# Moving the node-chunk checks to the end of each five-group step, and handing the one-hot matrices to TensorE in five parts per window

A Trainium2 kernel in raw Bass, reviewed for correctness before it was run.

## The reference

~~~python
import numpy as np
import jax
import jax.numpy as jnp
def _softmax(x, axis=-1):
    return jax.nn.softmax(x, axis=axis)
def _gelu(x):
    return jax.nn.gelu(x, approximate=True)
def _silu(x):
    return jax.nn.silu(x)
def _sigmoid(x):
    return jax.nn.sigmoid(x)
def _layernorm(x, axis=-1, eps=1e-05):
    m = jnp.mean(x, axis=axis, keepdims=True)
    v = jnp.var(x, axis=axis, keepdims=True)
    return (x - m) / jnp.sqrt(v + eps)
def _scatter_add(tgt, idx, src, axis=0):
    return tgt.at[idx].add(src)
def _segment_sum(src, seg, n):
    return jax.ops.segment_sum(src, seg, n)
kernel_name = 'mk_gnn_resnorm_d2_gnn_r8_38cfb3'
def setup_inputs(seed: int=0):
    np.random.seed(seed)
    _w = jnp.asarray
    def _rec_inputs():
        import jax
        import jax.numpy as jnp
        _gk = jax.random.key(seed)
        x = -0.0005121 + 1.001 * jax.random.normal(jax.random.fold_in(_gk, 1), (12500, 64), jnp.float32)
        src = jax.random.randint(jax.random.fold_in(_gk, 2), (400000,), 0, 12500, jnp.int32)
        dst = jax.random.randint(jax.random.fold_in(_gk, 3), (400000,), 0, 12500, jnp.int32)
        _o = jnp.argsort(dst, stable=True)
        src = src[_o]
        dst = dst[_o]
        edge_attr_64 = -9.77346e-05 + 0.999888 * jax.random.normal(jax.random.fold_in(_gk, 12), (400000, 64), jnp.float32)
        edge_type_8 = jax.random.randint(jax.random.fold_in(_gk, 13), (400000,), 0, 8, jnp.int32)
        edge_weight = jax.random.uniform(jax.random.fold_in(_gk, 14), (400000,), jnp.float32, 0.0, 1)
        return (x, src, dst, edge_attr_64, edge_type_8, edge_weight)
    x, src, dst, edge_attr_64, edge_type_8, edge_weight = _rec_inputs()
    def _L0_gnn_setup():
        import jax, jax.numpy as jnp
        import numpy as np
        N = 6250
        E = 100000
        H = 64
        R = 2
        def _gru_cell(x, h, w_ih, b_ih, w_hh, b_hh):
            gi = x @ w_ih.T + b_ih
            gh = h @ w_hh.T + b_hh
            i_r, i_z, i_n = jnp.split(gi, 3, axis=1)
            h_r, h_z, h_n = jnp.split(gh, 3, axis=1)
            r = jax.nn.sigmoid(i_r + h_r)
            z = jax.nn.sigmoid(i_z + h_z)
            n = jnp.tanh(i_n + r * h_n)
            return (1.0 - z) * n + z * h
        key = jax.random.key(seed)
        ks = jax.random.split(key, 10)
        s = 1.0 / np.sqrt(H)
        return {'hv': jax.random.normal(ks[0], (N, H), jnp.float32), 'he': jax.random.normal(ks[1], (E, H), jnp.float32), 'src': jax.random.randint(ks[2], (E,), 0, N, jnp.int32), 'dst': jax.random.randint(ks[3], (E,), 0, N, jnp.int32), 'w_msg': jax.random.uniform(ks[4], (R, 2 * H, 3 * H), jnp.float32, -s, s), 'b_msg': jax.random.uniform(ks[5], (R, 2 * H), jnp.float32, -s, s), 'w_ih': jax.random.uniform(ks[6], (R, 3 * H, 2 * H), jnp.float32, -s, s), 'w_hh': jax.random.uniform(ks[7], (R, 3 * H, H), jnp.float32, -s, s), 'b_ih': jax.random.uniform(ks[8], (R, 3 * H), jnp.float32, -s, s), 'b_hh': jax.random.uniform(ks[9], (R, 3 * H), jnp.float32, -s, s)}
    _L0_gnn_all = _L0_gnn_setup()
    _L0_gnn_in = {k: v for k, v in _L0_gnn_all.items() if k in ('w_msg', 'b_msg', 'w_ih', 'w_hh', 'b_ih', 'b_hh')}
    del _L0_gnn_all
    def _L1_gnn_setup():
        import jax, jax.numpy as jnp
        import numpy as np
        N_NODES = 12500
        N_EDGES = 400000
        N_RELS = 8
        F_IN = 64
        F_OUT = 64
        key = jax.random.key(seed)
        k1, k2, k3, k4, k5, k6 = jax.random.split(key, 6)
        X = jax.random.normal(k1, (N_NODES, F_IN), dtype=jnp.float32)
        W = jax.random.normal(k2, (N_RELS, F_IN, F_OUT), dtype=jnp.float32) * 0.1
        A = jax.random.uniform(k3, (N_EDGES,), dtype=jnp.float32)
        src = jax.random.randint(k4, (N_EDGES,), 0, N_NODES, dtype=jnp.int32)
        dst = jax.random.randint(k5, (N_EDGES,), 0, N_NODES, dtype=jnp.int32)
        etype = jax.random.randint(k6, (N_EDGES,), 0, N_RELS, dtype=jnp.int32)
        return {'X': X, 'W': W, 'A': A, 'src': src, 'dst': dst, 'etype': etype}
    _L1_gnn_all = _L1_gnn_setup()
    _L1_gnn_in = {k: v for k, v in _L1_gnn_all.items() if k in ('W',)}
    del _L1_gnn_all
    return {'x': x, 'src': src, 'dst': dst, 'edge_attr_64': edge_attr_64, 'edge_type_8': edge_type_8, 'edge_weight': edge_weight, 'L0_gnn_w_msg': _L0_gnn_in['w_msg'], 'L0_gnn_b_msg': _L0_gnn_in['b_msg'], 'L0_gnn_w_ih': _L0_gnn_in['w_ih'], 'L0_gnn_w_hh': _L0_gnn_in['w_hh'], 'L0_gnn_b_ih': _L0_gnn_in['b_ih'], 'L0_gnn_b_hh': _L0_gnn_in['b_hh'], 'L1_gnn_W': _L1_gnn_in['W']}
def reference(x, src, dst, edge_attr_64, edge_type_8, edge_weight, L0_gnn_w_msg, L0_gnn_b_msg, L0_gnn_w_ih, L0_gnn_w_hh, L0_gnn_b_ih, L0_gnn_b_hh, L1_gnn_W):
    import jax
    import jax.numpy as jnp
    def _L0_gnn_ref(hv, he, src, dst, w_msg, b_msg, w_ih, w_hh, b_ih, b_hh):
        import jax, jax.numpy as jnp
        import numpy as np
        N = 6250
        E = 100000
        H = 64
        R = 2
        def _gru_cell(x, h, w_ih, b_ih, w_hh, b_hh):
            gi = x @ w_ih.T + b_ih
            gh = h @ w_hh.T + b_hh
            i_r, i_z, i_n = jnp.split(gi, 3, axis=1)
            h_r, h_z, h_n = jnp.split(gh, 3, axis=1)
            r = jax.nn.sigmoid(i_r + h_r)
            z = jax.nn.sigmoid(i_z + h_z)
            n = jnp.tanh(i_n + r * h_n)
            return (1.0 - z) * n + z * h
        n_nodes = hv.shape[0]
        for t in range(R):
            msg_in = jnp.concatenate([hv[dst], hv[src], he], axis=1)
            e_act = msg_in @ w_msg[t].T + b_msg[t]
            a = jax.ops.segment_sum(e_act, dst, num_segments=n_nodes)
            hv = _gru_cell(a, hv, w_ih[t], b_ih[t], w_hh[t], b_hh[t])
        return hv
    def _L1_gnn_ref(X, W, A, src, dst, etype):
        import jax, jax.numpy as jnp
        import numpy as np
        N_NODES = 12500
        N_EDGES = 400000
        N_RELS = 8
        F_IN = 64
        F_OUT = 64
        XW = jnp.einsum('nf,rfo->rno', X, W)
        msg = XW[etype, src] * A[:, None]
        Y = jax.ops.segment_sum(msg, dst, num_segments=X.shape[0])
        return Y
    x = _layernorm(x + _L0_gnn_ref(x, edge_attr_64, src, dst, L0_gnn_w_msg, L0_gnn_b_msg, L0_gnn_w_ih, L0_gnn_w_hh, L0_gnn_b_ih, L0_gnn_b_hh), axis=-1)
    x = _layernorm(x + _L1_gnn_ref(x, L1_gnn_W, edge_weight, src, dst, edge_type_8), axis=-1)
    return x
_drawn_inputs = setup_inputs
def setup_inputs(seed=0):
    import zlib
    import numpy as np
    out = dict(_drawn_inputs(seed))
    spreads = {}
    factors = {'L0_gnn_b_ih': 2.925, 'L0_gnn_b_hh': 3.268}
    for name, (base, spread) in spreads.items():
        noise = np.random.default_rng([zlib.crc32(name.encode()), seed]).standard_normal(out[name].shape)
        drawn = base * np.exp(spread * noise) if base else spread * noise
        out[name] = jnp.asarray(drawn.astype(out[name].dtype))
    for name, factor in factors.items():
        out[name] = (out[name] * factor).astype(out[name].dtype)
    return out
~~~

## The kernel before

This version passed the check below.

~~~python
from contextlib import ExitStack
import concourse.bass as bass
from concourse import mybir
F32 = mybir.dt.float32
I32 = mybir.dt.int32
ALU = mybir.AluOpType
ACT = mybir.ActivationFunctionType
AX = mybir.AxisListType
P = 128
G = 25
SLOTS = 5
CHECK = 2
W = 66
C = 500
CP, CJ = 125, 4
PAD = 512
EPS = 1e-5
def gnn_program(nc, x, xT, src, dst, etype, eweight, he, w_edge, w_dst, w_node, w_a, w_sel, w_rel, out):
    N, H = x.shape
    E = he.shape[0]
    ROUNDS = w_edge.shape[1]
    RELS = w_rel.shape[1] // H
    NG = E // (P * G)
    ITERS = NG // SLOTS
    CHUNKS = N // C
    NW = N + P
    PASSES = ROUNDS + 1
    K_NODE = H + 3
    assert NG * P * G == E and ITERS * SLOTS == NG and CHUNKS * C == N and H == 64 and CP * CJ == C
    he_v = he.rearrange("(g p t) f -> g p (t f)", p=P, t=G)
    x_v = x.rearrange("(c p j) f -> c p (j f)", p=CP, j=CJ)
    out_v = out.rearrange("(c p j) f -> c p (j f)", p=CP, j=CJ)
    hv_d = nc.dram_tensor("hv_d", [N, H], F32).ap()
    y_d = nc.dram_tensor("y_d", [N, H], F32).ap()
    xw_d = nc.dram_tensor("xw_d", [N * RELS, H], F32).ap()
    relidx_d = nc.dram_tensor("relidx_d", [P, NG * G], I32).ap()
    hv_v = hv_d.rearrange("(c p j) f -> c p (j f)", p=CP, j=CJ)
    y_v = y_d.rearrange("(c p j) f -> c p (j f)", p=CP, j=CJ)
    xw_v = xw_d.rearrange("(c p j r) f -> c p (j r f)", p=CP, j=CJ, r=RELS)
    ctx = ExitStack()
    with ctx:
        def sb(name, shape, dt=F32):
            return ctx.enter_context(nc.sbuf_tensor(name, shape, dt))
        def ps(name):
            return ctx.enter_context(nc.psum_tensor(name, [P, PAD], F32))
        def sem(name):
            return ctx.enter_context(nc.semaphore(name))
        sums = sb("sums", [P, NW])
        nodes = sb("nodes", [K_NODE, NW])
        srcidx = sb("srcidx", [P, NG * G], I32)
        dstrel = sb("dstrel", [P, NG, G])
        msg = sb("msg", [P, SLOTS, G, W])
        edge_area = sb("edge_area", [P, 2 * G * H])
        he_t = edge_area[:, :].rearrange("p (a f) -> p a f", a=2)
        ewt = edge_area[:, 0:NG * G]
        onehot = sb("onehot", [P, G, P])
        idx_now = sb("idx_now", [P, SLOTS, G], I32)
        dst_now = sb("dst_now", [P, G])
        ewt_now = sb("ewt_now", [P, G])
        iota = sb("iota", [P, P])
        ident = sb("ident", [P, P])
        ones = sb("ones", [P, P])
        lim = sb("lim", [P, 2, NG])
        limT = sb("limT", [NG, 2])
        diag = sb("diag", [NG, 2, NG])
        plan = sb("plan", [P, 3, NG], I32)
        wedge = sb("wedge", [P, ROUNDS, P])
        wdst = sb("wdst", [H + 1, ROUNDS, P])
        wnode = sb("wnode", [K_NODE, ROUNDS, 2 * P])
        wa = sb("wa", [P, ROUNDS, 2 * P])
        wsel = sb("wsel", [K_NODE, H + 1])
        wrel = sb("wrel", [H, RELS * H])
        eps = sb("eps", [P, 1])
        mean = sb("mean", [P, CJ])
        var = sb("var", [P, CJ])
        std = sb("std", [P, CJ])
        ready = sb("ready", [P, ITERS + 3], I32)
        limits = sb("limits", [P, CHUNKS])
        least = sb("least", [P, ITERS])
        dh, a_t, r_t, z_t, t_t = [sb(n, [P, C])[:, :] for n in ("dh", "a_t", "r_t", "z_t", "t_t")]
        n_t, hn_t = a_t, r_t
        nm = sb("nm", [P, CJ * H])[:, :]
        xw_t = edge_area[:, 0:CJ * RELS * H]
        o = CJ * RELS * H
        yT_t = edge_area[:, o:o + C]
        x_t = edge_area[:, o + C:o + C + CJ * H]
        sq = edge_area[:, o + C + CJ * H:o + C + 2 * CJ * H]
        assert o + C + 2 * CJ * H <= 2 * G * H and NG * G <= 2 * G * H
        yf_t, xf_t, rows_t, sqf = dh, a_t[:, 0:CJ * H], r_t[:, 0:CJ * H], z_t[:, 0:CJ * H]
        relf = sums[:, 0:NG * G]
        relidx = sums[:, NG * G:2 * NG * G].bitcast(I32)
        type_t = sums[:, 2 * NG * G:3 * NG * G].bitcast(I32)
        dsti = sums[:, 3 * NG * G:4 * NG * G].bitcast(I32)
        passed = sums[:, 0:ITERS * CHUNKS].rearrange("p (i c) -> p i c", c=CHUNKS)
        later = onehot[:, :, :].rearrange("p a b -> p (a b)")[:, 0:ITERS * NG].rearrange("p (i g) -> p i g", g=NG)
        pS, pH, pD, pA, pR, pN, pT, pI = [ps(n) for n in ("pS", "pH", "pD", "pA", "pR", "pN", "pT", "pI")]
        pY = pT
        numbers = pI[:, 0:P]
        pX = [pD, pA, pR, pN]
        const_in = sem("const_in")
        nodes_in = sem("nodes_in")
        src_in = sem("src_in")
        dst_in = sem("dst_in")
        type_in = sem("type_in")
        iota_made = sem("iota_made")
        memory_set = sem("memory_set")
        lims_found = sem("lims_found")
        lims_turned = sem("lims_turned")
        diag_made = sem("diag_made")
        lims_spread = sem("lims_spread")
        plan_made = sem("plan_made")
        dve_step = sem("dve_step")
        relidx_made = sem("relidx_made")
        relidx_out = sem("relidx_out")
        relidx_in = sem("relidx_in")
        ewt_in = sem("ewt_in")
        masks_made = sem("masks_made")
        he_in = [sem(f"he_in{n}") for n in range(2)]
        idx_staged = sem("idx_staged")
        gathered = [sem(f"gathered{n}") for n in range(SLOTS)]
        slot_free = [sem(f"slot_free{n}") for n in range(PASSES)]
        onehots_ready = [sem(f"onehots_ready{n}") for n in range(PASSES)]
        window_summed = [sem(f"window_summed{n}") for n in range(PASSES)]
        pass_done = sem("pass_done")
        check_due = sem("check_due")
        deg_spread = sem("deg_spread")
        dh_made = sem("dh_made")
        a_made = sem("a_made")
        a_copied = sem("a_copied")
        gates_made = sem("gates_made")
        rz_made = sem("rz_made")
        n_arg_made = sem("n_arg_made")
        n_made = sem("n_made")
        hn_made = sem("hn_made")
        hv_kept = sem("hv_kept")
        hn_turned = sem("hn_turned")
        rows_made = sem("rows_made")
        rows_out = sem("rows_out")
        x_in = sem("x_in")
        var_made = sem("var_made")
        std_made = sem("std_made")
        y_made = sem("y_made")
        y_turned = sem("y_turned")
        yT_made = sem("yT_made")
        y_out = sem("y_out")
        xw_made = sem("xw_made")
        xw_by_act = sem("xw_by_act")
        xw_by_dve = sem("xw_by_dve")
        xw_out = sem("xw_out")
        y_in = sem("y_in")
        sums_copied = sem("sums_copied")
        sums_turned = sem("sums_turned")
        var2_made = sem("var2_made")
        std2_made = sem("std2_made")
        fin_made = sem("fin_made")
        fin_out = sem("fin_out")
        wait_over = sem("wait_over")
        def cols(c):
            return bass.ds(c * C, C)
        def ready_chunks(eng, check, chunk):
            low = eng.value_load(ready[0:1, bass.ds(check, 1)], min_val=0, max_val=CHUNKS)
            high = eng.value_load(ready[0:1, bass.ds(check + 1, 1)], min_val=0, max_val=CHUNKS)
            with eng.If(low < high):
                with eng.Fori(low, high) as c:
                    chunk(nc.s_assert_within(c, min_val=0, max_val=CHUNKS - 1))
                eng.sem_inc(wait_over, 1)
        block = ctx.enter_context(nc.Block())
        @block.sync
        def _(sp):
            sp.dma_start(srcidx[:, :], src).then_inc(src_in, 16)
            sp.dma_start(dsti, dst).then_inc(dst_in, 16)
            sp.dma_start(wedge[:, :, :], w_edge).then_inc(const_in, 16)
            sp.dma_start(wdst[:, :, :], w_dst).then_inc(const_in, 16)
            sp.dma_start(wnode[:, :, :], w_node).then_inc(const_in, 16)
            sp.dma_start(wa[:, :, :], w_a).then_inc(const_in, 16)
            sp.dma_start(wsel[:, :], w_sel).then_inc(const_in, 16)
            sp.dma_start(wrel[:, :], w_rel).then_inc(const_in, 16)
            sp.dma_start(type_t, etype).then_inc(type_in, 16)
            sp.dma_start(nodes[0:H, 0:N], xT).then_inc(nodes_in, 16)
            sp.wait_ge(relidx_made, 1)
            sp.dma_start(relidx_d, relidx).then_inc(relidx_out, 16)
            with sp.Fori(0, ITERS) as i:
                for s in range(SLOTS):
                    sp.wait_ge(slot_free[0], i * SLOTS + (SLOTS, SLOTS, SLOTS + 1, SLOTS + 2, SLOTS + 3)[s])
                    sp.sem_inc(wait_over, 1)
                    sp.dma_start(he_t[:, s % 2, :],
                                 he_v[bass.ds(i * SLOTS + s, 1), :, :].rearrange("a p f -> p (a f)"))\
                      .then_inc(he_in[s % 2], 16)
            sp.wait_ge(idx_staged, ROUNDS * NG)
            sp.wait_ge(relidx_out, 16)
            sp.dma_start(srcidx[:, :], relidx_d).then_inc(relidx_in, 16)
            sp.wait_ge(pass_done, ROUNDS)
            sp.wait_ge(xw_out, 16 * CHUNKS)
            sp.dma_start(ewt, eweight).then_inc(ewt_in, 16)
            sp.wait_ge(fin_out, 16 * CHUNKS)
        @block.gpsimd
        def _(pool):
            pool.iota(iota[:, :], [[1, P]], base=0, channel_multiplier=0,
                      allow_small_or_imprecise_dtypes=True).then_inc(iota_made, 1)
            pool.memset(ident[:, :], 0.0).then_inc(iota_made, 1)
            pool.wait_ge(iota_made, 2)
            pool.affine_select(out=ident[:, :], in_=ident[:, :], compare_op=ALU.not_equal, fill=1.0,
                               base=0, pattern=[[-1, P]], channel_multiplier=1).then_inc(iota_made, 1)
            pool.memset(ones[:, :], 1.0).then_inc(iota_made, 1)
            pool.memset(later, 0.0).then_inc(masks_made, 1)
            pool.iota(limits[:, :], [[C, CHUNKS]], base=C, channel_multiplier=0,
                      allow_small_or_imprecise_dtypes=True).then_inc(masks_made, 1)
            pool.wait_ge(masks_made, 2)
            pool.affine_select(out=later, in_=later, compare_op=ALU.is_ge, fill=float(N), base=-CHECK,
                               pattern=[[-SLOTS, ITERS], [1, NG]], channel_multiplier=0).then_inc(masks_made, 1)
            for p in range(PASSES):
                table = (x, hv_d, xw_d)[p]
                if p > 0:
                    pool.wait_ge(xw_out if p == ROUNDS else rows_out, 16 * CHUNKS)
                with pool.Fori(0, ITERS) as i:
                    for s in range(SLOTS):
                        pool.wait_ge(idx_staged, i * SLOTS + (p * NG + s + 1))
                        pool.sem_inc(wait_over, 1)
                        pool.wait_ge(slot_free[p], i * SLOTS + (s + 1))
                        pool.sem_inc(wait_over, 1)
                        for t in range(G):
                            pool.indirect_dma_start(
                                msg[:, s, t, 0:H], None, table,
                                bass.IndirectOffsetOnAxis(idx_now[:, s, t:t + 1], 0)).then_inc(gathered[s], 16)
        @block.scalar
        def _(act):
            for p in range(PASSES):
                n = p * CHUNKS
                last = p == ROUNDS - 1
                def gru_chunk(c):
                    if last:
                        act.dma_start(x_t[0:CP, :], x_v[bass.ds(c, 1), :, :].rearrange("a p f -> p (a f)"))\
                           .then_inc(x_in, 16)
                    act.wait_ge(a_made, c + (n + 1))
                    nc.scalar.copy(a_t, pA[:, 0:C]).then_inc(a_copied, 1)
                    act.wait_ge(gates_made, c + (n + 1))
                    nc.scalar.activation(r_t[0:H, :], pR[0:H, 0:C], ACT.Sigmoid).then_inc(rz_made, 1)
                    nc.scalar.activation(z_t[0:H, :], pR[H:2 * H, 0:C], ACT.Sigmoid).then_inc(rz_made, 1)
                    act.wait_ge(n_arg_made, c + (n + 1))
                    nc.scalar.activation(n_t[0:H, :], t_t[0:H, :], ACT.Tanh).then_inc(n_made, 1)
                    if not last:
                        act.wait_ge(hn_made, c + (n + 1))
                        nc.scalar.copy(nodes[0:H, cols(c)], hn_t[0:H, :]).then_inc(hv_kept, 1)
                        act.wait_ge(rows_made, c + (n + 1))
                        act.dma_start(hv_v[bass.ds(c, 1), :, :].rearrange("a p f -> p (a f)"), nm[0:CP, :])\
                           .then_inc(rows_out, 16)
                        act.wait_ge(rows_out, c * 16 + (16 * n + 16))
                        return
                    act.wait_ge(var_made, c + 1)
                    nc.scalar.activation(std[0:CP, :], var[0:CP, :], ACT.Sqrt, scale=1.0 / H,
                                         bias=eps[0:CP, :]).then_inc(std_made, 1)
                    act.wait_ge(y_made, c + 1)
                    act.dma_start(y_v[bass.ds(c, 1), :, :].rearrange("a p f -> p (a f)"), nm[0:CP, :])\
                       .then_inc(y_out, 16)
                    act.wait_ge(y_turned, c + 1)
                    nc.scalar.copy(yT_t[0:H, :], pY[0:H, 0:C]).then_inc(yT_made, 1)
                    for j in (0, 1):
                        act.wait_ge(xw_made, c * CJ + (j + 1))
                        nc.scalar.copy(xw_t[0:CP, j * PAD:(j + 1) * PAD], pX[j][0:CP, :]).then_inc(xw_by_act, 1)
                    act.wait_ge(xw_by_act, c * 2 + 2)
                    act.sem_inc(wait_over, 1)
                    act.wait_ge(xw_by_dve, c * 2 + 2)
                    act.dma_start(xw_v[bass.ds(c, 1), :, :].rearrange("a p f -> p (a f)"), xw_t[0:CP, :])\
                       .then_inc(xw_out, 16)
                    act.wait_ge(y_out, c * 16 + 16)
                    act.sem_inc(wait_over, 1)
                    act.wait_ge(xw_out, c * 16 + 16)
                def final_chunk(c):
                    act.dma_start(xf_t[0:CP, :], y_v[bass.ds(c, 1), :, :].rearrange("a p f -> p (a f)"))\
                       .then_inc(y_in, 16)
                    nc.scalar.copy(yf_t[0:H, :], sums[0:H, cols(c)]).then_inc(sums_copied, 1)
                    act.wait_ge(var2_made, c + 1)
                    nc.scalar.activation(std[0:CP, :], var[0:CP, :], ACT.Sqrt, scale=1.0 / H,
                                         bias=eps[0:CP, :]).then_inc(std2_made, 1)
                    act.wait_ge(fin_made, c + 1)
                    act.dma_start(out_v[bass.ds(c, 1), :, :].rearrange("a p f -> p (a f)"), nm[0:CP, :])\
                       .then_inc(fin_out, 16)
                    act.wait_ge(fin_out, c * 16 + 16)
                def chunk(c):
                    (final_chunk if p == ROUNDS else gru_chunk)(c)
                    act.sem_inc(wait_over, 1)
                if p == 0:
                    act.wait_ge(src_in, 16)
                if p == ROUNDS:
                    act.wait_ge(relidx_in, 16)
                with act.Fori(0, ITERS) as i:
                    for s in range(SLOTS):
                        act.wait_ge(slot_free[p], i * SLOTS + (s + 1))
                        nc.scalar.copy(idx_now[:, s, :], srcidx[:, bass.ds((i * SLOTS + s) * G, G)])\
                          .then_inc(idx_staged, 1)
                        if s == CHECK - 1:
                            if p == 0:
                                act.wait_ge(plan_made, 6)
                            if p == ROUNDS:
                                act.wait_ge(check_due, i + p * (ITERS + 1))
                                act.sem_inc(wait_over, 1)
                            ready_chunks(act, i, chunk)
                act.wait_ge(check_due, p * (ITERS + 1) + ITERS)
                ready_chunks(act, ITERS, chunk)
                act.wait_ge(check_due, (p + 1) * (ITERS + 1))
                ready_chunks(act, ITERS + 1, chunk)
        @block.tensor
        def _(pe):
            pe.wait_ge(iota_made, 4)
            pe.wait_ge(lims_found, 2)
            nc.tensor.transpose(pS[0:NG, 0:P], lim[:, 0, :], ident[:, :]).then_inc(lims_turned, 1)
            nc.tensor.transpose(pS[0:NG, P:2 * P], lim[:, 1, :], ident[:, :]).then_inc(lims_turned, 1)
            pe.wait_ge(diag_made, 2)
            nc.tensor.matmul(pH[:, 0:2 * NG], ones[0:NG, :], diag[:, :, :].rearrange("p a b -> p (a b)"),
                             start=True, stop=True).then_inc(lims_spread, 1)
            pe.wait_ge(plan_made, 6)
            pe.wait_ge(memory_set, 5)
            pe.wait_ge(const_in, 16 * 6)
            pe.wait_ge(nodes_in, 16)
            for p in range(PASSES):
                n = p * CHUNKS
                last = p == ROUNDS - 1
                def gru_chunk(c):
                    nc.tensor.matmul(pD[0:H + 1, 0:C], wsel[:, :], nodes[:, cols(c)], start=True, stop=True)\
                      .then_inc(deg_spread, 1)
                    nc.tensor.matmul(pA[:, 0:C], wedge[:, p, :], sums[:, cols(c)], start=True, stop=False)
                    nc.tensor.matmul(pR[:, 0:C], wnode[:, p, 0:P], nodes[:, cols(c)], start=True, stop=False)
                    nc.tensor.matmul(pN[:, 0:C], wnode[:, p, P:2 * P], nodes[:, cols(c)], start=True, stop=False)
                    pe.wait_ge(dh_made, c + (n + 1))
                    nc.tensor.matmul(pA[:, 0:C], wdst[:, p, :], dh[0:H + 1, :], start=False, stop=True)\
                      .then_inc(a_made, 1)
                    pe.wait_ge(a_copied, c + (n + 1))
                    nc.tensor.matmul(pR[:, 0:C], wa[:, p, 0:P], a_t, start=False, stop=True)
                    nc.tensor.matmul(pN[:, 0:C], wa[:, p, P:2 * P], a_t, start=False, stop=True)\
                      .then_inc(gates_made, 1)
                    pe.wait_ge(hn_made, c + (n + 1))
                    pe.sem_inc(wait_over, 1)
                    hn_rows = hn_t[0:H, :].rearrange("f (p j) -> f j p", j=CJ)
                    for j in range(CJ):
                        turned = nc.tensor.transpose(pT[0:CP, j * H:(j + 1) * H], hn_rows[:, j, :], ident[0:H, 0:H])
                    turned.then_inc(hn_turned, 1)
                    if not last:
                        return
                    pe.wait_ge(y_made, c + 1)
                    pe.sem_inc(wait_over, 1)
                    for j in range(CJ):
                        turned = nc.tensor.transpose(pY[0:H, j * CP:(j + 1) * CP], nm[0:CP, j * H:(j + 1) * H],
                                                     ident[0:CP, 0:CP])
                    turned.then_inc(y_turned, 1)
                    pe.wait_ge(yT_made, c + 1)
                    pe.sem_inc(wait_over, 1)
                    for j in range(CJ):
                        nc.tensor.matmul(pX[j][0:CP, :], yT_t[0:H, j * CP:(j + 1) * CP], wrel[:, :],
                                         start=True, stop=True).then_inc(xw_made, 1)
                    pe.wait_ge(xw_by_act, c * 2 + 2)
                    pe.sem_inc(wait_over, 1)
                    pe.wait_ge(xw_by_dve, c * 2 + 2)
                    pe.sem_inc(wait_over, 1)
                def final_chunk(c):
                    pe.wait_ge(sums_copied, c + 1)
                    pe.sem_inc(wait_over, 1)
                    y_rows = yf_t[0:H, :].rearrange("f (p j) -> f j p", j=CJ)
                    for j in range(CJ):
                        turned = nc.tensor.transpose(pT[0:CP, j * H:(j + 1) * H], y_rows[:, j, :], ident[0:H, 0:H])
                    turned.then_inc(sums_turned, 1)
                chunk = final_chunk if p == ROUNDS else gru_chunk
                features = H + 1 if p == 0 else H
                with pe.Fori(0, ITERS) as i:
                    for s in range(SLOTS):
                        g = i * SLOTS + s
                        windows = pe.value_load(plan[0:1, 1, bass.ds(g, 1)], min_val=1, max_val=P)
                        before = pe.value_load(plan[0:1, 2, bass.ds(g, 1)], min_val=0, max_val=NG * P)
                        pe.wait_ge(gathered[s], i * (16 * G) + (p * 16 * G * ITERS + 16 * G))
                        pe.sem_inc(wait_over, 1)
                        if p == 0:
                            pe.wait_ge(he_in[s % 2], i * (48 if s % 2 == 0 else 32) + 16 * (s // 2 + 1))
                            pe.sem_inc(wait_over, 1)
                        with pe.Fori(0, windows) as w:
                            pe.wait_ge(onehots_ready[p], before + w + 1)
                            pe.sem_inc(wait_over, 1)
                            for t in range(G):
                                done = nc.tensor.matmul(pS[0:features, 0:P], msg[:, s, t, 0:features], onehot[:, t, :],
                                                        start=t == 0, stop=t == G - 1)
                            if p == 0:
                                for t in range(G):
                                    done = nc.tensor.matmul(pH[H:2 * H, 0:P], he_t[:, s % 2, t * H:(t + 1) * H],
                                                            onehot[:, t, :], start=t == 0, stop=t == G - 1)
                            done.then_inc(window_summed[p], 1)
                        if s == CHECK - 1:
                            pe.wait_ge(check_due, i + (p * (ITERS + 1) + 1))
                            pe.sem_inc(wait_over, 1)
                            ready_chunks(pe, i + 1, chunk)
                pe.wait_ge(check_due, (p + 1) * (ITERS + 1))
                ready_chunks(pe, ITERS + 1, chunk)
        @block.vector
        def _(dve):
            steps = 0
            def chained(instruction):
                nonlocal steps
                steps += 1
                instruction.then_inc(dve_step, 1)
                dve.wait_ge(dve_step, steps)
            nc.vector.memset(msg[:, :, :, H:H + 1], 1.0).then_inc(slot_free[0], SLOTS)
            chained(nc.vector.memset(nodes[H:K_NODE, :], 1.0))
            nc.vector.memset(nodes[H:H + 1, :], 0.0).then_inc(memory_set, 1)
            nc.vector.memset(eps[:, :], EPS).then_inc(memory_set, 1)
            dve.wait_ge(iota_made, 4)
            nc.vector.tensor_copy(numbers, iota[:, :])
            dve.wait_ge(dst_in, 16)
            chained(nc.vector.tensor_copy(dstrel[:, :, :].rearrange("p a b -> p (a b)"), dsti))
            nc.vector.tensor_reduce(lim[:, 0, :], dstrel[:, :, :], axis=AX.X, op=ALU.max).then_inc(lims_found, 1)
            nc.vector.tensor_reduce(lim[:, 1, :], dstrel[:, :, :], axis=AX.X, op=ALU.min, negate=True)\
              .then_inc(lims_found, 1)
            dve.wait_ge(src_in, 16)
            chained(nc.vector.tensor_scalar(relf, srcidx[:, :], float(RELS), None, op0=ALU.mult))
            dve.wait_ge(type_in, 16)
            nc.vector.tensor_tensor(relidx, relf, type_t, op=ALU.add).then_inc(relidx_made, 1)
            dve.wait_ge(lims_turned, 2)
            chained(nc.vector.tensor_reduce(limT[:, :], pS[0:NG, 0:2 * P].rearrange("p (a b) -> p a b", a=2),
                                            axis=AX.X, op=ALU.max))
            for a in range(2):
                nc.vector.tensor_scalar(diag[:, a, :], ident[0:NG, 0:NG], limT[:, a:a + 1], None, op0=ALU.mult)\
                  .then_inc(diag_made, 1)
            dve.wait_ge(lims_spread, 1)
            greatest, neg_least = pH[:, 0:NG], pH[:, NG:2 * NG]
            nc.vector.tensor_scalar(plan[:, 0, :], neg_least, -1.0, None, op0=ALU.mult).then_inc(plan_made, 1)
            chained(nc.vector.tensor_copy(lim[:, 0, :], neg_least))
            nc.vector.tensor_tensor(dstrel[:, :, :], dstrel[:, :, :],
                                    lim[:, 0, :].unsqueeze(2).broadcast_to([P, NG, G]), op=ALU.add)
            chained(nc.vector.tensor_tensor(plan[:, 1, :], greatest, lim[:, 0, :], op=ALU.add))
            chained(nc.vector.tensor_scalar(plan[:, 1, :], plan[:, 1, :], P.bit_length() - 1, None,
                                            op0=ALU.arith_shift_right))
            chained(nc.vector.tensor_scalar(lim[:, 1, :], plan[:, 1, :], 1.0, None, op0=ALU.add))
            nc.vector.tensor_copy(plan[:, 1, :], lim[:, 1, :]).then_inc(plan_made, 1)
            chained(nc.vector.tensor_tensor_scan(lim[:, 0, :], ones[:, 0:NG], lim[:, 1, :], initial=0.0,
                                                 op0=ALU.mult, op1=ALU.add))
            nc.vector.tensor_tensor(plan[:, 2, :], lim[:, 0, :], lim[:, 1, :], op=ALU.subtract).then_inc(plan_made, 1)
            dve.drain()
            chained(nc.vector.tensor_copy(lim[:, 1, :], plan[:, 0, :]))
            dve.wait_ge(masks_made, 3)
            chained(nc.vector.tensor_tensor(later, later, lim[:, 1, :].unsqueeze(1).broadcast_to([P, ITERS, NG]),
                                            op=ALU.max))
            chained(nc.vector.tensor_reduce(least[:, :], later, axis=AX.X, op=ALU.min))
            chained(nc.vector.tensor_tensor(passed, least[:, :].unsqueeze(2).broadcast_to([P, ITERS, CHUNKS]),
                                            limits[:, :].unsqueeze(1).broadcast_to([P, ITERS, CHUNKS]), op=ALU.is_ge))
            chained(nc.vector.tensor_reduce(least[:, :], passed, axis=AX.X, op=ALU.add))
            nc.vector.tensor_copy(ready[:, 2:ITERS + 2], least[:, :]).then_inc(plan_made, 1)
            nc.vector.memset(ready[:, 0:2], 0).then_inc(plan_made, 1)
            nc.vector.memset(ready[:, ITERS + 2:ITERS + 3], CHUNKS).then_inc(plan_made, 1)
            dve.wait_ge(relidx_out, 16)
            nc.vector.memset(sums[:, :], 0.0).then_inc(memory_set, 1)
            dve.wait_ge(plan_made, 6)
            dve.wait_ge(const_in, 16 * 6)
            dve.wait_ge(nodes_in, 16)
            dve.drain().then_inc(memory_set, 2)
            for p in range(PASSES):
                n = p * CHUNKS
                last = p == ROUNDS - 1
                def gru_chunk(c):
                    dve.wait_ge(deg_spread, c + (n + 1))
                    nc.vector.tensor_tensor(dh[0:H + 1, :], nodes[0:H + 1, cols(c)], pD[0:H + 1, 0:C],
                                            op=ALU.mult).then_inc(dh_made, 1)
                    dve.wait_ge(rz_made, c * 2 + (2 * n + 2))
                    nc.vector.tensor_tensor(t_t[0:H, :], r_t[0:H, :], pN[0:H, 0:C], op=ALU.mult)
                    dve.drain()
                    nc.vector.tensor_tensor(t_t[0:H, :], t_t[0:H, :], pN[H:2 * H, 0:C], op=ALU.add)\
                      .then_inc(n_arg_made, 1)
                    dve.wait_ge(n_made, c + (n + 1))
                    nc.vector.tensor_tensor(t_t[0:H, :], nodes[0:H, cols(c)], n_t[0:H, :], op=ALU.subtract)
                    dve.drain()
                    nc.vector.tensor_tensor(t_t[0:H, :], t_t[0:H, :], z_t[0:H, :], op=ALU.mult)
                    dve.drain()
                    nc.vector.tensor_tensor(hn_t[0:H, :], n_t[0:H, :], t_t[0:H, :], op=ALU.add)\
                      .then_inc(hn_made, 1)
                    dve.wait_ge(hn_turned, c + (n + 1))
                    if not last:
                        nc.vector.tensor_copy(nm[0:CP, :], pT[0:CP, 0:CJ * H]).then_inc(rows_made, 1)
                        return
                    dve.sem_inc(wait_over, 1)
                    dve.wait_ge(x_in, c * 16 + 16)
                    norm_rows(x_t, x_t, sq, c, var_made, std_made).then_inc(y_made, 1)
                    for j in (2, 3):
                        dve.wait_ge(xw_made, c * CJ + (j + 1))
                        nc.vector.tensor_copy(xw_t[0:CP, j * PAD:(j + 1) * PAD], pX[j][0:CP, :])\
                          .then_inc(xw_by_dve, 1)
                def norm_rows(x_rows, sum_rows, square_rows, c, var_ready, std_ready):
                    rows, squares, result, turned = [
                        a[0:CP, 0:CJ * H].rearrange("p (j f) -> p j f", j=CJ) for a in (sum_rows, square_rows, nm, pT)]
                    old = x_rows[0:CP, :].rearrange("p (j f) -> p j f", j=CJ)
                    nc.vector.tensor_tensor(rows, old, turned, op=ALU.add)
                    dve.drain()
                    nc.vector.tensor_reduce(mean[0:CP, :], rows, axis=AX.X, op=ALU.add)
                    dve.drain()
                    nc.vector.tensor_scalar(mean[0:CP, :], mean[0:CP, :], -1.0 / H, None, op0=ALU.mult)
                    dve.drain()
                    nc.vector.tensor_tensor(rows, rows, mean[0:CP, :].unsqueeze(2).broadcast_to([CP, CJ, H]), op=ALU.add)
                    dve.drain()
                    nc.vector.tensor_tensor(squares, rows, rows, op=ALU.mult)
                    dve.drain()
                    nc.vector.tensor_reduce(var[0:CP, :], squares, axis=AX.X, op=ALU.add).then_inc(var_ready, 1)
                    dve.wait_ge(std_ready, c + 1)
                    nc.vector.reciprocal(mean[0:CP, :], std[0:CP, :])
                    dve.drain()
                    return nc.vector.tensor_tensor(result, rows, mean[0:CP, :].unsqueeze(2).broadcast_to([CP, CJ, H]),
                                                   op=ALU.mult)
                def final_chunk(c):
                    dve.wait_ge(sums_turned, c + 1)
                    dve.sem_inc(wait_over, 1)
                    dve.wait_ge(y_in, c * 16 + 16)
                    norm_rows(xf_t, rows_t, sqf, c, var2_made, std2_made).then_inc(fin_made, 1)
                if p > 0:
                    dve.drain().then_inc(slot_free[p], SLOTS)
                    nc.vector.memset(sums[0:H, :], 0.0)
                if p == ROUNDS:
                    dve.wait_ge(ewt_in, 16)
                chunk = final_chunk if p == ROUNDS else gru_chunk
                with dve.Fori(0, ITERS) as i:
                    for s in range(SLOTS):
                        g = i * SLOTS + s
                        first = dve.value_load(plan[0:1, 0, bass.ds(g, 1)], min_val=0, max_val=N - 1)
                        windows = dve.value_load(plan[0:1, 1, bass.ds(g, 1)], min_val=1, max_val=P)
                        before = dve.value_load(plan[0:1, 2, bass.ds(g, 1)], min_val=0, max_val=NG * P)
                        nc.vector.tensor_copy(dst_now[:, :], dstrel[:, bass.ds(g, 1), :].rearrange("p a t -> p (a t)"))
                        if p == ROUNDS:
                            nc.vector.tensor_copy(ewt_now[:, :], edge_area[:, bass.ds(g * G, G)])
                        with dve.Fori(0, windows) as w:
                            dve.drain()
                            for t in range(G):
                                if p == ROUNDS:
                                    made = nc.vector.tensor_scalar(onehot[:, t, :], numbers, dst_now[:, t:t + 1],
                                                                   ewt_now[:, t:t + 1], op0=ALU.is_equal, op1=ALU.mult)
                                else:
                                    made = nc.vector.tensor_scalar(onehot[:, t, :], numbers, dst_now[:, t:t + 1],
                                                                   None, op0=ALU.is_equal)
                            made.then_inc(onehots_ready[p], 1)
                            dve.wait_ge(window_summed[p], before + w + 1)
                            dve.sem_inc(wait_over, 1)
                            dve.drain()
                            nc.vector.tensor_scalar(dst_now[:, :], dst_now[:, :], -float(P), None, op0=ALU.add)
                            span = bass.ds(nc.s_assert_within(first + w * P, min_val=0, max_val=N - 1), P)
                            nc.vector.tensor_tensor(sums[0:H, span], sums[0:H, span], pS[0:H, 0:P], op=ALU.add)
                            if p == 0:
                                nc.vector.tensor_tensor(nodes[H:H + 1, span], nodes[H:H + 1, span],
                                                        pS[H:H + 1, 0:P], op=ALU.add)
                                nc.vector.tensor_tensor(sums[H:2 * H, span], sums[H:2 * H, span],
                                                        pH[H:2 * H, 0:P], op=ALU.add)
                        dve.drain()
                        dve.sem_inc(slot_free[p], 1)
                        if s == CHECK - 1:
                            dve.drain().then_inc(check_due, 1)
                            ready_chunks(dve, i + 1, chunk)
                dve.drain().then_inc(check_due, 1)
                ready_chunks(dve, ITERS + 1, chunk)
                dve.drain().then_inc(pass_done, 1)
def kernel(x, src, dst, edge_attr_64, edge_type_8, edge_weight, L0_gnn_w_msg, L0_gnn_b_msg, L0_gnn_w_ih,
           L0_gnn_w_hh, L0_gnn_b_ih, L0_gnn_b_hh, L1_gnn_W):
    import numpy as np
    import concourse.bacc as bacc
    from concourse.bass_utils import run_bass_kernel_spmd
    R, H3, _ = L0_gnn_w_ih.shape
    H = H3 // 3
    def by_partition(a):
        return np.asarray(a).reshape(-1, P, G).transpose(1, 0, 2).reshape(P, -1)
    w_msg = np.asarray(L0_gnn_w_msg).transpose(2, 0, 1)
    w_ih = np.asarray(L0_gnn_w_ih).transpose(2, 0, 1)
    w_hh = np.asarray(L0_gnn_w_hh).transpose(2, 0, 1)
    b_ih, b_hh = np.asarray(L0_gnn_b_ih), np.asarray(L0_gnn_b_hh)
    w_node = np.zeros((H + 3, R, 4 * H), w_hh.dtype)
    w_node[:H, :, :H3] = w_hh
    w_node[H + 1, :, :H3] = b_hh
    w_node[H + 2, :, :2 * H] = b_ih[:, :2 * H]
    w_node[H + 2, :, H3:] = b_ih[:, 2 * H:]
    w_a = np.zeros((2 * H, R, 4 * H), w_ih.dtype)
    w_a[:, :, :2 * H] = w_ih[:, :, :2 * H]
    w_a[:, :, H3:] = w_ih[:, :, 2 * H:]
    w_sel = np.zeros((H + 3, H + 1), np.float32)
    w_sel[H, :H] = 1
    w_sel[H + 1, H] = 1
    arrays = {
        "x": np.asarray(x),
        "xT": np.asarray(x).T,
        "src": by_partition(src),
        "dst": by_partition(dst),
        "etype": by_partition(edge_type_8),
        "eweight": by_partition(edge_weight),
        "he": np.asarray(edge_attr_64),
        "w_edge": w_msg[H:],
        "w_dst": np.concatenate([w_msg[:H], np.asarray(L0_gnn_b_msg)[None]]),
        "w_node": w_node,
        "w_a": w_a,
        "w_sel": w_sel,
        "w_rel": np.asarray(L1_gnn_W).transpose(1, 0, 2).reshape(H, -1),
    }
    arrays = {f"in_{k}": np.ascontiguousarray(v) for k, v in arrays.items()}
    nc = bacc.Bacc("TRN2", target_bir_lowering=False, num_devices=1)
    args = [nc.dram_tensor(k, v.shape, mybir.dt.from_np(v.dtype), kind="ExternalInput").ap() for k, v in arrays.items()]
    out = nc.dram_tensor("out_rows", np.asarray(x).shape, F32, kind="ExternalOutput").ap()
    gnn_program(nc, *args, out)
    r = run_bass_kernel_spmd(nc, [arrays], core_ids=[0])
    return r.results[0]["out_rows"]
~~~

## The change

The kernel interleaves edge aggregation with per-node chunk updates. The chunk check now comes once per loop trip, after all five slots, so one table of `ITERS + 2` thresholds serves every step and the separate tail check disappears. All five index slots of the next trip are also staged before ScalarE enters a chunk, so gathers run during the chunk. Within a window, VectorE signals after every `PART` = 5 one-hot matrices, so TensorE starts its 25 accumulating matmuls while the remaining one-hots are still being made.

~~~diff
--- before.py
+++ after.py
@@ -8,9 +8,9 @@
 AX = mybir.AxisListType
 P = 128
 G = 25
 SLOTS = 5
-CHECK = 2
+PART = 5
 W = 66
 C = 500
 CP, CJ = 125, 4
 PAD = 512
@@ -73,9 +73,9 @@
         eps = sb("eps", [P, 1])
         mean = sb("mean", [P, CJ])
         var = sb("var", [P, CJ])
         std = sb("std", [P, CJ])
-        ready = sb("ready", [P, ITERS + 3], I32)
+        ready = sb("ready", [P, ITERS + 2], I32)
         limits = sb("limits", [P, CHUNKS])
         least = sb("least", [P, ITERS])
         dh, a_t, r_t, z_t, t_t = [sb(n, [P, C])[:, :] for n in ("dh", "a_t", "r_t", "z_t", "t_t")]
         n_t, hn_t = a_t, r_t
@@ -118,12 +118,12 @@
         he_in = [sem(f"he_in{n}") for n in range(2)]
         idx_staged = sem("idx_staged")
         gathered = [sem(f"gathered{n}") for n in range(SLOTS)]
         slot_free = [sem(f"slot_free{n}") for n in range(PASSES)]
-        onehots_ready = [sem(f"onehots_ready{n}") for n in range(PASSES)]
+        onehots_ready = [{t: sem(f"onehots_ready{n}_{t}") for t in range(0, G, PART)} for n in range(PASSES)]
         window_summed = [sem(f"window_summed{n}") for n in range(PASSES)]
         pass_done = sem("pass_done")
-        check_due = sem("check_due")
+        step_done = sem("step_done")
         deg_spread = sem("deg_spread")
         dh_made = sem("dh_made")
         a_made = sem("a_made")
         a_copied = sem("a_copied")
@@ -156,11 +156,11 @@
         fin_out = sem("fin_out")
         wait_over = sem("wait_over")
         def cols(c):
             return bass.ds(c * C, C)
-        def ready_chunks(eng, check, chunk):
-            low = eng.value_load(ready[0:1, bass.ds(check, 1)], min_val=0, max_val=CHUNKS)
-            high = eng.value_load(ready[0:1, bass.ds(check + 1, 1)], min_val=0, max_val=CHUNKS)
+        def ready_chunks(eng, step, chunk):
+            low = eng.value_load(ready[0:1, bass.ds(step, 1)], min_val=0, max_val=CHUNKS)
+            high = eng.value_load(ready[0:1, bass.ds(step + 1, 1)], min_val=0, max_val=CHUNKS)
             with eng.If(low < high):
                 with eng.Fori(low, high) as c:
                     chunk(nc.s_assert_within(c, min_val=0, max_val=CHUNKS - 1))
                 eng.sem_inc(wait_over, 1)
@@ -205,9 +205,9 @@
             pool.memset(later, 0.0).then_inc(masks_made, 1)
             pool.iota(limits[:, :], [[C, CHUNKS]], base=C, channel_multiplier=0,
                       allow_small_or_imprecise_dtypes=True).then_inc(masks_made, 1)
             pool.wait_ge(masks_made, 2)
-            pool.affine_select(out=later, in_=later, compare_op=ALU.is_ge, fill=float(N), base=-CHECK,
+            pool.affine_select(out=later, in_=later, compare_op=ALU.is_ge, fill=float(N), base=-SLOTS,
                                pattern=[[-SLOTS, ITERS], [1, NG]], channel_multiplier=0).then_inc(masks_made, 1)
             for p in range(PASSES):
                 table = (x, hv_d, xw_d)[p]
                 if p > 0:
@@ -287,19 +287,16 @@
                     for s in range(SLOTS):
                         act.wait_ge(slot_free[p], i * SLOTS + (s + 1))
                         nc.scalar.copy(idx_now[:, s, :], srcidx[:, bass.ds((i * SLOTS + s) * G, G)])\
                           .then_inc(idx_staged, 1)
-                        if s == CHECK - 1:
-                            if p == 0:
-                                act.wait_ge(plan_made, 6)
-                            if p == ROUNDS:
-                                act.wait_ge(check_due, i + p * (ITERS + 1))
-                                act.sem_inc(wait_over, 1)
-                            ready_chunks(act, i, chunk)
-                act.wait_ge(check_due, p * (ITERS + 1) + ITERS)
+                    if p == 0:
+                        act.wait_ge(plan_made, 5)
+                    if p == ROUNDS:
+                        act.wait_ge(step_done, i + p * ITERS)
+                        act.sem_inc(wait_over, 1)
+                    ready_chunks(act, i, chunk)
+                act.wait_ge(step_done, (p + 1) * ITERS)
                 ready_chunks(act, ITERS, chunk)
-                act.wait_ge(check_due, (p + 1) * (ITERS + 1))
-                ready_chunks(act, ITERS + 1, chunk)
         @block.tensor
         def _(pe):
             pe.wait_ge(iota_made, 4)
             pe.wait_ge(lims_found, 2)
@@ -307,9 +304,9 @@
             nc.tensor.transpose(pS[0:NG, P:2 * P], lim[:, 1, :], ident[:, :]).then_inc(lims_turned, 1)
             pe.wait_ge(diag_made, 2)
             nc.tensor.matmul(pH[:, 0:2 * NG], ones[0:NG, :], diag[:, :, :].rearrange("p a b -> p (a b)"),
                              start=True, stop=True).then_inc(lims_spread, 1)
-            pe.wait_ge(plan_made, 6)
+            pe.wait_ge(plan_made, 5)
             pe.wait_ge(memory_set, 5)
             pe.wait_ge(const_in, 16 * 6)
             pe.wait_ge(nodes_in, 16)
             for p in range(PASSES):
@@ -357,9 +354,8 @@
                     y_rows = yf_t[0:H, :].rearrange("f (p j) -> f j p", j=CJ)
                     for j in range(CJ):
                         turned = nc.tensor.transpose(pT[0:CP, j * H:(j + 1) * H], y_rows[:, j, :], ident[0:H, 0:H])
                     turned.then_inc(sums_turned, 1)
-                chunk = final_chunk if p == ROUNDS else gru_chunk
                 features = H + 1 if p == 0 else H
                 with pe.Fori(0, ITERS) as i:
                     for s in range(SLOTS):
                         g = i * SLOTS + s
@@ -370,24 +366,22 @@
                         if p == 0:
                             pe.wait_ge(he_in[s % 2], i * (48 if s % 2 == 0 else 32) + 16 * (s // 2 + 1))
                             pe.sem_inc(wait_over, 1)
                         with pe.Fori(0, windows) as w:
-                            pe.wait_ge(onehots_ready[p], before + w + 1)
-                            pe.sem_inc(wait_over, 1)
                             for t in range(G):
+                                if t % PART == 0:
+                                    pe.wait_ge(onehots_ready[p][t], before + w + 1)
+                                    pe.sem_inc(wait_over, 1)
                                 done = nc.tensor.matmul(pS[0:features, 0:P], msg[:, s, t, 0:features], onehot[:, t, :],
                                                         start=t == 0, stop=t == G - 1)
                             if p == 0:
                                 for t in range(G):
                                     done = nc.tensor.matmul(pH[H:2 * H, 0:P], he_t[:, s % 2, t * H:(t + 1) * H],
                                                             onehot[:, t, :], start=t == 0, stop=t == G - 1)
                             done.then_inc(window_summed[p], 1)
-                        if s == CHECK - 1:
-                            pe.wait_ge(check_due, i + (p * (ITERS + 1) + 1))
-                            pe.sem_inc(wait_over, 1)
-                            ready_chunks(pe, i + 1, chunk)
-                pe.wait_ge(check_due, (p + 1) * (ITERS + 1))
-                ready_chunks(pe, ITERS + 1, chunk)
+                    pe.wait_ge(step_done, i + (p * ITERS + 1))
+                    pe.sem_inc(wait_over, 1)
+                    ready_chunks(pe, i + 1, final_chunk if p == ROUNDS else gru_chunk)
         @block.vector
         def _(dve):
             steps = 0
             def chained(instruction):
@@ -440,12 +434,11 @@
                                             limits[:, :].unsqueeze(1).broadcast_to([P, ITERS, CHUNKS]), op=ALU.is_ge))
             chained(nc.vector.tensor_reduce(least[:, :], passed, axis=AX.X, op=ALU.add))
             nc.vector.tensor_copy(ready[:, 2:ITERS + 2], least[:, :]).then_inc(plan_made, 1)
             nc.vector.memset(ready[:, 0:2], 0).then_inc(plan_made, 1)
-            nc.vector.memset(ready[:, ITERS + 2:ITERS + 3], CHUNKS).then_inc(plan_made, 1)
             dve.wait_ge(relidx_out, 16)
             nc.vector.memset(sums[:, :], 0.0).then_inc(memory_set, 1)
-            dve.wait_ge(plan_made, 6)
+            dve.wait_ge(plan_made, 5)
             dve.wait_ge(const_in, 16 * 6)
             dve.wait_ge(nodes_in, 16)
             dve.drain().then_inc(memory_set, 2)
             for p in range(PASSES):
@@ -507,9 +500,8 @@
                     dve.drain().then_inc(slot_free[p], SLOTS)
                     nc.vector.memset(sums[0:H, :], 0.0)
                 if p == ROUNDS:
                     dve.wait_ge(ewt_in, 16)
-                chunk = final_chunk if p == ROUNDS else gru_chunk
                 with dve.Fori(0, ITERS) as i:
                     for s in range(SLOTS):
                         g = i * SLOTS + s
                         first = dve.value_load(plan[0:1, 0, bass.ds(g, 1)], min_val=0, max_val=N - 1)
@@ -526,9 +518,10 @@
                                                                    ewt_now[:, t:t + 1], op0=ALU.is_equal, op1=ALU.mult)
                                 else:
                                     made = nc.vector.tensor_scalar(onehot[:, t, :], numbers, dst_now[:, t:t + 1],
                                                                    None, op0=ALU.is_equal)
-                            made.then_inc(onehots_ready[p], 1)
+                                if t % PART == PART - 1:
+                                    made.then_inc(onehots_ready[p][t - PART + 1], 1)
                             dve.wait_ge(window_summed[p], before + w + 1)
                             dve.sem_inc(wait_over, 1)
                             dve.drain()
                             nc.vector.tensor_scalar(dst_now[:, :], dst_now[:, :], -float(P), None, op0=ALU.add)
@@ -540,13 +533,10 @@
                                 nc.vector.tensor_tensor(sums[H:2 * H, span], sums[H:2 * H, span],
                                                         pH[H:2 * H, 0:P], op=ALU.add)
                         dve.drain()
                         dve.sem_inc(slot_free[p], 1)
-                        if s == CHECK - 1:
-                            dve.drain().then_inc(check_due, 1)
-                            ready_chunks(dve, i + 1, chunk)
-                dve.drain().then_inc(check_due, 1)
-                ready_chunks(dve, ITERS + 1, chunk)
+                    dve.drain().then_inc(step_done, 1)
+                    ready_chunks(dve, i + 1, final_chunk if p == ROUNDS else gru_chunk)
                 dve.drain().then_inc(pass_done, 1)
 def kernel(x, src, dst, edge_attr_64, edge_type_8, edge_weight, L0_gnn_w_msg, L0_gnn_b_msg, L0_gnn_w_ih,
            L0_gnn_w_hh, L0_gnn_b_ih, L0_gnn_b_hh, L1_gnn_W):
     import numpy as np
~~~

## The check

The check is the build for the chip, then a run in the instruction-level simulator with its race detector on. The run must end, and the outputs must be finite and agree with the reference within bounds. The ways it can end:

A. it passes
B. a data race: two accesses to the same memory (SBUF, PSUM or DRAM) that nothing orders, a PSUM bank conflict among them
C. a semaphore race: a wait that different increments can meet, or an increment or clear that is not ordered with a wait and can change what the wait sees
D. deadlock or hang: instructions wait on each other for ever, whether the build finds the cycle, the simulator stops, or the run times out
E. NaN or inf turns up in an output or on the way
F. wrong values: finite, but they differ from the reference by more than the check allows
G. a read of memory that was never written or still holds another tile's data, or an access out of bounds
H. the build refuses the kernel: no space, an operand or instruction that the hardware rules do not allow, or a check of the builder such as low-precision accumulation
I. the chip stops the program with an error

## The review, before the run

Sizes: NG = 125, ITERS = 25, CHUNKS = 25, PASSES = 3, G = 25.

**Threshold table.** With `base=-SLOTS`, row i of `later` keeps groups g >= 5(i+1) and fills the rest with N. `least[i]` is therefore the smallest first node still to come after step i. For i = 24 no group is left, so the row is all 12500. The last limit is also 12500, so the count is 25. That makes `ready[26]` = CHUNKS without the removed memset. `ready` has 27 columns: 0 and 1 are zeroed, and 2 to 26 are copied. The highest read is `step + 1` = 26, so nothing is out of bounds or unwritten. Later windows start at or above `least[i]`, so finished chunks are not touched again.

**plan_made.** The increments are three for `plan`, one for the copy into `ready` and one for its memset. All three waits were lowered to 5.

**step_done.** VectorE adds 25 per pass. TensorE waits for `i + (p * ITERS + 1)`, which is the increment of its own step. ScalarE in the last pass waits for `i + p * ITERS`, which is the end of step i-1, and then handles `ready[i]..ready[i+1]`. After its loop it waits for `(p + 1) * ITERS` and handles entries 25 and 26. VectorE and TensorE call `ready_chunks(…, i + 1, …)`, so all three engines walk the same chunk ranges.

**Deadlock.** ScalarE in trip i needs `slot_free` up to 5i+5, which means groups through 5i-1. VectorE posts all of those before entering the chunks of step i-1. ScalarE therefore always reaches the chunk VectorE is waiting in. After set-up, Pool and SP wait only on staging, slots, finished outputs and `pass_done`. At pass ends, `rows_out` and `xw_out` still reach 400.

**One-hot parts (least trusted).** VectorE increments at t = 4, 9, 14, 19, 24 with keys `t - PART + 1` = 0, 5, 10, 15, 20. TensorE waits on the same keys at t % 5 == 0. Each gets one increment per window, matching `before + w + 1`. The increment sits on the fifth producer, and the in-order VectorE completion it relies on was already used for all 25.

- Write after read on `onehot`: the next window follows `dve.wait_ge(window_summed[p], before + w + 1)`, attached to the last matmul. The Trainium skill's TensorE page says matmuls complete in program order.
- `pS` and `pH` reuse: VectorE's additions from the previous window precede `dve.drain()` and the first part's increment, so an early `start` matmul cannot overtake them.
- PSUM banks: VectorE now reads `numbers` in `pI` while TensorE writes `pS`. The Trainium skill's PSUM page makes a collision a matter of the same bank and quadrant. Each of the eight `[P, 512]` fp32 tensors fills one 2 KiB bank, and TensorE never writes `pI`.

**Other reuse.**
- `idx_now`: rewriting still follows gather, matmul, `window_summed` and `slot_free`.
- `he_t`: the SP thresholds (5, 5, 6, 7, 8) cover alternating buffers, including slot 4 followed by slot 0.
- `nodes`: ScalarE's copies precede its pass-1 staging, which orders TensorE through the gathers.
- `sums` in the last pass: ScalarE copies after the `step_done` wait, while VectorE blocks on `sums_turned`.
- `x_t` in pass 1: ScalarE has already waited for `slot_free[1]`, after every pass-0 read of `he_t`.
- `nm`, `xw_t`, `pT`: their chains inside the chunk bodies are unchanged.

**Build.** There are 81 named semaphores. `wait_over` reaches a few thousand, below the 30000 that `gathered` already reaches, and nothing waits on it. No reference to `CHECK` or `check_due` remains. The five waits reuse one register expression.

**Numerics.** The matmul order and accumulation groups are unchanged, with `start` at t = 0 and `stop` at t = 24. Only the time at which chunks run has moved.

Chances: A 91%, B 3%, C 1.5%, D 2%, E 0.3%, F 1%, G 0.4%, H 0.6%, I 0.2%.
Forecast: A.

## The result

The version passed the check.

## Why

The version before the change and the version after it both passed. No run with a single part left out is shown, so the reasons below come from the code, and every slip named here is not run.

**One-hot parts.** VectorE signals with `made.then_inc(onehots_ready[p][t - PART + 1], 1)` at t = 4, 9, 14, 19, 24, so the keys are 0, 5, 10, 15, 20. TensorE waits on the same keys with `pe.wait_ge(onehots_ready[p][t], before + w + 1)`. Each key gains one per window and has one producer, so the value names exactly one window. While TensorE reads one part, VectorE writes later slices of `onehot`, and the bytes are disjoint.
- The scheme needs `PART` to divide `G`. With `PART = 4` the dictionary would hold a key 24 that no t increments, since 24 % 4 is 0 and not 3. TensorE would stop inside the window at t = 24. VectorE, past all 25 one-hots, would stand at its `window_summed` wait, which only TensorE's last matmul can satisfy.

**Accumulator reuse.** TensorE may now write `pS` early in a window. The `dve.drain()` at the top of the window body follows the preceding additions out of `pS` and comes before the first part's increment, so the `start` matmul cannot overtake them. In the other direction, `dve.wait_ge(window_summed[p], before + w + 1)` holds VectorE's reads and its next one-hots until the last matmul is done.

**PSUM banks.** VectorE reads `numbers` in `pI` while TensorE writes `pS`. Each PSUM tensor is `[P, PAD]` fp32, which is 2 KiB per partition, so each has its own bank. TensorE writes nothing to `pI`.

**Threshold table.** With `base=-SLOTS`, row 24 keeps no group, every entry is 12500, and the count of limits reached is 25. That is why the memset of CHUNKS could be removed.
- With the old base of -2, row 24 would keep groups 122 to 124. Their least node is at most 12499, so at most 24 chunks would be released. `rows_out` would end at no more than 384, and Pool's wait for `16 * CHUNKS` = 400 would never be met.

**Counters.** `plan_made` gets three increments for `plan` and two for `ready`, which is 5, and all three waits say 5. A wait left at 6 would never end.

**Chunk timing.** `pe.wait_ge(step_done, i + (p * ITERS + 1))` is what keeps a GRU chunk's first matmuls, which read `nodes` and `sums`, behind VectorE's additions. In the last pass, ScalarE's `slot_free` waits reach 125, which covers groups 0 to 119. Only `act.wait_ge(step_done, (p + 1) * ITERS)` covers groups 120 to 124 before the first copy out of `sums` that follows the loop.

**Not settled.** A group holds 3200 edges at about 32 per node, so it spans about 100 nodes and probably needs one window. The run therefore may not have exercised `w` ≥ 1. Whether the change saves time is not shown.

## On a chip

No chip run is shown. Each part's increment sits on the fifth VectorE instruction, and the code relies on the four earlier one-hot writes being visible by then; the earlier version relied on the same thing for 25, also only in the simulator as far as shown. The concurrent access to `pI` and `pS` rests on the skill's PSUM page, which reports different banks running clean on trn2.

## The review in hindsight

The forecast was right. What decided it was matching the two key sets, `t - PART + 1` on VectorE and `t % PART == 0` on TensorE, and then checking that the `dve.drain()` at the top of the window precedes the first part's increment. That closed one new overlap, early matmuls into `pS`. Working `ready[26]` out to 25 from the last row of `later` closed the second risk, the removed memset.

One sentence says more than the code shows: "The five waits reuse one register expression." The Python loop over t builds `before + w + 1` anew for each wait. Whether registers are shared is not visible; the successful build shows that the registers sufficed, not that they are shared.

The review also did not ask whether any group needs a second window, which bears on how much of the window loop a pass proves.

## What to carry to other kernels

When one handoff is split into parts, list the keys or counts the producer raises and those the consumer waits for, and check that the part size divides the whole. Then look at what the consumer may now start early, and find the line that orders its first write after the last read of the same accumulator. When a sentinel entry of a schedule table is removed, compute the last row by hand and compare it with the totals that later waits expect.
